# A change to a kernel

A Trainium2 kernel in raw Bass for eight cores. Each change is traced through the code before it is run; then its result is given, and at the end why.

## The inputs

From the reference program:

~~~python
kernel_name = 'mk_seq_postln_d1_jaxref_r4_085bc8'
~~~

The reference program's inputs, by name, type and shape, before any split over the cores:

~~~text
L0_attn_x: float32 [8, 1024, 256]
L0_attn_ln_gamma: float32 [256]
L0_attn_ln_beta: float32 [256]
L0_attn_Wq: float32 [256, 256]
L0_attn_bq: float32 [256]
L0_attn_Wk: float32 [256, 256]
L0_attn_bk: float32 [256]
L0_attn_Wv: float32 [256, 256]
L0_attn_bv: float32 [256]
L0_attn_Wo: float32 [256, 256]
L0_attn_bo: float32 [256]
L0_ffn_W_r: float32 [256, 256]
L0_ffn_W_k: float32 [256, 256]
L0_ffn_W_v: float32 [256, 256]
L0_ffn_mu_r: float32 [256]
L0_ffn_mu_k: float32 [256]
~~~

## The kernel

This version passes the check below. Parts that the changes do not touch are left out, as marked.

~~~python
from contextlib import ExitStack
# ... lines 2 to 8 stand in the diff
NCORES = 8
P = 128
L, D = 1024, 256
H, DH = 16, 16
HG = 4
NG = H // HG
NT = L // P
CH = 512
CT = CH // P
HALVES = L // CH
KC = D // P
PAIR = DH // 2
ROWS = PAIR * H
FEED = ((0, 2), (2, 4), (4, 6), (6, 7), (7, 8))
FEED_PLACE = ((0, 0), (1, 0), (0, 0), (1, 0), (1, 1))
BEFORE = {2: 0, 3: 1, 4: 1}
NE = len(FEED)
# ... lines 26 to 38 stand in the diff
GAMMA, BETA, BQ, BK, BV, MU_R, MU_K = range(len(VECTORS))
S1_BANKS, S2_BANKS, ACC, DENSE = (0, 1, 2), (3, 4, 5), 6, 7
N1, N2 = len(S1_BANKS), len(S2_BANKS)
STAGES = [(t0, t1, g) for t0, t1 in ((0, CT), (CT, CT + ET), (CT + ET, NT)) for g in range(NG)]
# ... lines 43 to 56 stand in the diff
    order = before[:1]
    for j in range(max(t0, t1 - t0)):
        order += diagonal[j:j + 1] + before[1 + j:2 + j]
    return [(j, max(0, j - t0) * P, j >= t0) for j in order]
ITEMS = [first_pass_items(t0, t1) for t0, t1, g in STAGES]
UNITS = [(n, *u) for n, (t0, t1, g) in enumerate(STAGES) for u in second_pass_units(t0, t1)]
WIDTH = [(STAGES[n][1] - STAGES[n][0]) * P - o for n, j, o, _ in UNITS]
# ... lines 64 to 70 stand in the diff
READY = [max(n for n, (t0, t1, g) in enumerate(STAGES) if t0 < FEED[e][1] <= t1) for e in range(NE)]
READ_BY = {"vproj": "vout", "oturn": "onorm", "aturn": "atT", "oproj": "y", "yturn": "y1T", "kproj": "relu", "rproj": "gate",
           "kv": "ff"}
def attention_order():
    steps, now = [], 30.0
    free = {"DVE": now, "ACT": now, "POOL": now, "SP": now}
    stacks = [[31.5 + 2.2 * g for g in range(NG)], [55 + 3 * g for g in range(NG)]]
    shifted, banks, opened = [1e9] * NS, {}, set()
    last_use = dict.fromkeys(range(1 + N1), 0.0)
    items = [(n, i) for n in range(NS) for i in range(len(ITEMS[n]))]
    item, entry, piece = 0, 0, 0
# ... lines 82 to 88 stand in the diff
    def cost(step):
        kind = step[0]
        return {"mturn": 0.1, "vproj": 0.9, "oturn": 0.45, "aturn": 0.45, "yturn": 0.45}.get(kind, 2.0)
    def feed_forward(e):
        half = (FEED[e][1] - FEED[e][0]) / ET
# ... lines 94 to 103 left out
    while item < len(items) or piece < len(PIECES) or chains or feed < NE:
# ... lines 105 to 118 left out
        chains = [c for c in chains if c[1]]
# ... lines 120 to 130 left out
        s1_open = len(s1_read) < N1 or s1_read[-N1] <= now
        n = items[item][0] if item < len(items) else 0
        if turns and s1_open:
            step = turns[0][1].pop(0)[0]
            steps.append(step)
# ... lines 136 to 149 stand in the diff
        elif piece < len(PIECES) and cut.get(PIECES[piece][0], 1e9) <= now:
            U, k = PIECES[piece]
# ... lines 152 to 154 left out
            if U == LAST_UNIT[UNITS[U][0]] and piece == LAST_PIECE[U] + 1:
                m = UNITS[U][0]
# ... lines 157 to 175 stand in the diff
            steps.append(step)
            now += cost(step)
# ... lines 178 to 184 left out
STEPS, DENSE_BANK = attention_order()
def slots(kinds, number):
    which = [s for s in STEPS if s[0] in kinds]
    return {s: (k % number, k // number) for k, s in enumerate(which)}
S1_SLOT = slots(("max", "mturn"), N1)
# ... lines 190 to 192 left out
    for step, b in DENSE_BANK.items():
# ... lines 194 to 196 left out
DENSE_SLOT = dense_slots()
def program(nc, x, vectors, wq, wk, wv, bo, wo, wr, wkk, wvv, cos, sin, out):
    ctx = ExitStack()
    with ctx:
        scope = [ctx]
        def sb(name, shape, dt=F32):
            return scope[-1].enter_context(nc.sbuf_tensor(name, shape, dt))
        def dram(name, shape, dt):
            return nc.dram_tensor(name, shape, dt, kind="Internal").ap()
        def sem(name):
# ... lines 207 to 235 stand in the diff
        NORM0, NORM1, NORM2 = 0, HALVES, HALVES + NE
        stats = sb("stats", [P, HALVES + 2 * NE, CT, 6])
# ... lines 238 to 249 left out
        late_q = sb("late_q", [P, 2, CH])
# ... lines 251 to 258 stand in the diff
        probs = sb("probs", [P, RING, HG, CH])
# ... lines 260 to 271 left out
        s_vectors, s_bo, s_ones = sem("vectors_loaded"), sem("bo_loaded"), sem("ones_rows_loaded")
        s_w = {n: sem(f"w_{n}_loaded") for n in weight}
        s_table = [sem(f"tables_loaded{u}") for u in range(HALVES)]
        s_written = [sem(f"parts_written{u}") for u in range(HALVES)]
        s_stack = [[sem(f"stack_loaded{u}{g}") for g in range(NG)] for u in range(HALVES)]
# ... lines 277 to 286 stand in the diff
        s_xn, s_turned, s_xnT = sem("x_normalised"), sem("x_turned"), sem("xnT_out")
        s_proj = {n: sem(f"{n}_projected") for n in "qk"}
        s_mul = {n: sem(f"{n}_products") for n in "qk"}
# ... lines 290 to 297 stand in the diff
        s2_filled = [sem(f"second_scores{s}") for s in range(N2)]
        s2_read = [sem(f"weights_made{s}") for s in range(N2)]
        s_highest, s_splitstep, s_split = sem("highest"), sem("max_split_steps"), sem("max_split")
        s_cut, s_pv = sem("diagonal_cut"), sem("values_summed")
        s_osum, s_orec, s_onorm = sem("sums_out"), sem("sums_reciprocal"), sem("attention_normalised")
# ... lines 303 to 318 left out
        def tokens(u):
            return slice(u * CH, (u + 1) * CH)
# ... lines 321 to 334 left out
        with nc.Block() as block:
            @block.sync
            def _(sp):
                def load_weight(n):
                    sp.dma_start(w_sb[n][:, :, :], weight[n].rearrange("(k p) n -> p k n", p=P)).then_inc(s_w[n], 16)
# ... lines 340 to 342 left out
                def load_tables(u):
# ... lines 344 to 371 stand in the diff
                load_weight("q")
                load_weight("o")
                sp.dma_start(bo_row[:, :], bo).then_inc(s_bo, 16)
                load_x(1)
                load_tables(0)
# ... lines 377 to 387 stand in the diff
                for step in STEPS:
# ... lines 389 to 393 left out
                    elif kind == "mwrite":
# ... lines 395 to 398 left out
                        sp.wait_ge(s1_read[slot], use + 1)
                        sp.dma_start(m_dram[n, 0:number], mturn[0:number, n % 2, :]).then_inc(s_mwrite[n], 16)
                    elif kind == "mload":
# ... lines 402 to 410 stand in the diff
                        sp.dma_start(out[step_tokens(e)].rearrange("(t p) d -> p t d", p=P), tiled(zo, e))\
                          .then_inc(s_out[e], 16)
                for e in range(NE):
                    sp.wait_ge(s_out[e], 16)
            @block.gpsimd
            def _(pool):
                constant = [0]
                def link(ins):
                    constant[0] += 1
                    ins.then_inc(s_const, 1)
                    pool.wait_ge(s_const, constant[0])
                variances = [0]
                def reciprocal_deviation(norm, i, tiles, moments, done):
# ... lines 424 to 427 left out
                        .then_inc(s_vare, 1)
# ... lines 429 to 471 stand in the diff
                    pool.tensor_tensor(dst[:, :, :], late_q[:, :, :],
                                       table[:, tokens(1)].unsqueeze(1).to_broadcast([P, 2, CH]), ALU.mult)\
# ... lines 474 to 487 stand in the diff
                    if kind == "cut":
                        U = step[1]
# ... lines 490 to 515 left out
            def _(dve):
# ... lines 517 to 535 left out
                def products(n, u, c):
# ... lines 537 to 542 left out
                    ins.then_inc(s_mul[n], 1)
                def rotate(n, u):
# ... lines 545 to 550 stand in the diff
                    moments(NORM0, u, src, CT, s_mv0)
# ... lines 552 to 557 stand in the diff
                rotate("k", 0)
                dve.wait_ge(s_rot["k"], 2)
# ... lines 560 to 582 stand in the diff
                    ins.then_inc(s_splitstep, 1)
                    dve.wait_ge(s_splitstep, splits[0])
                for step in STEPS:
                    kind = step[0]
                    if kind == "max":
# ... lines 588 to 591 left out
                        bank = banks[S1_BANKS[slot]]
# ... lines 593 to 608 stand in the diff
                        m = HG * (t1 - t0)
                        for i in range(max(0, len(ITEMS[n]) - N1), len(ITEMS[n])):
                            slot, use = S1_SLOT["max", n, i]
                            dve.wait_ge(s1_read[slot], use + 1)
# ... lines 613 to 616 left out
                    elif kind == "split":
# ... lines 618 to 620 left out
                        if n:
# ... lines 622 to 634 stand in the diff
                        slot, use = S1_SLOT["mturn", n]
# ... lines 636 to 642 stand in the diff
                        t0, t1, g = STAGES[n]
# ... lines 644 to 713 left out
            def _(act):
                def turn_out(u):
                    for k in range(KC):
                        act.wait_ge(s_turned, KC * u + k + 1)
# ... lines 718 to 730 stand in the diff
                        act.wait_ge(*filled(("vproj", t)))
                        act.activation(v_pad[:, t, :, 0:DH], bank_of(("vproj", t))[:, 0:D].rearrange("p (h d) -> p h d", h=H),
# ... lines 733 to 760 stand in the diff
                        i = step[1]
                        U, heads = ENTRIES[i]
                        w = WIDTH[U]
# ... lines 764 to 770 stand in the diff
                        n = step[1]
# ... lines 772 to 809 left out
            def _(pe):
# ... lines 811 to 829 left out
                def rows_times(bank, src, w, tiles=ET):
# ... lines 831 to 834 left out
                    return ins
# ... lines 836 to 843 stand in the diff
                for k in range(KC):
                    pe.matmul(banks[S2_BANKS[2]][:, 0:D], col[:, BV, k:k + 1].to_broadcast([P, P]), w_sb["o"][:, k, :],
                              start=(k == 0), stop=False)
                pe.matmul(banks[S2_BANKS[2]][:, 0:D], ones_row[:, :], bo_row[:, :], start=False, stop=True)\
# ... lines 848 to 854 stand in the diff
                project("q", 1)
# ... lines 856 to 858 left out
                def opened(step):
                    b, use = DENSE_SLOT[step]
                    if use:
                        pe.wait_ge(dense_read[b], use)
                    elif b:
                        pe.wait_ge(s1_read[b - 1], S1_USES[b - 1])
# ... lines 865 to 896 stand in the diff
                        U, heads = ENTRIES[i]
# ... lines 898 to 915 stand in the diff
                        g = STAGES[n][2]
# ... lines 917 to 1023 left out
~~~

## The check

Each version is built for the chip and then run in the instruction-level simulator with its race detector on. The run must end, and the outputs must be finite and agree with the reference within bounds. A version can fail by a data race, a semaphore race, a deadlock, NaN or inf, wrong values, a read of memory that it has not written, or a refusal by the build. The simulator fills memory that was never written with NaN and refuses most reads of bytes that still belong to an earlier tile.

## Change 1, to the kernel above

~~~diff
--- before.py
+++ after.py
@@ -2,7 +2,8 @@
 import concourse.bass as bass
 from concourse import mybir
 F32 = mybir.dt.float32
-BF16 = mybir.dt.bfloat16
+F16 = mybir.dt.float16
+I32 = mybir.dt.int32
 ALU = mybir.AluOpType
 ACT = mybir.ActivationFunctionType
 AX = mybir.AxisListType
@@ -26,13 +27,18 @@
 ET = max(t1 - t0 for t0, t1 in FEED)
 ST = ET * P
 EPS = 1e-5
-LOWEST = -3.0e38
-QPART = (0, 1, 2, 0, 1, 0)
-KPART = (0, 0, 0, 1, 1, 2)
+QPART = (0, 0, 1)
+KPART = (0, 1, 0)
 SLOTS = len(QPART)
-QRUNS = ((0, 3), (3, 2), (5, 1))
 STACK = SLOTS * DH
-SHIFT = 3
+SHIFT = 2
+HALF = P // 2
+PAIRS = H // 2
+GP = HG // 2
+MSCALE = 2.0 ** -14
+MASKED, SELECT = -65504.0, 32768.0
+TINY = 1e-30
+EXPONENT_MASK = 0x7F800000
 VW = 32
 RING = 4
 VECTORS = ("gamma", "beta", "bq", "bk", "bv", "mu_r", "mu_k")
@@ -43,14 +49,15 @@
 NS = len(STAGES)
 WARM = 36
 def packed(w):
-    n = max(1, min(HG, CH // w))
-    return [tuple(range(h, h + n)) for h in range(0, HG, n)]
+    if w <= CH // 2:
+        return [((0, 2), (1, 3))]
+    return [((0,), (1,)), ((2,), (3,))]
 def first_pass_items(t0, t1):
     out = []
     for t in range(t0, t1):
         for half in range(t // CT + 1):
             w = CH if half < t // CT else (t % CT + 1) * P
-            out += [(t, half, heads, w, half == t // CT) for heads in packed(w)]
+            out += [(t, half, heads, w, half == t // CT) for both in packed(w) for heads in both]
     return out
 def second_pass_units(t0, t1):
     before, diagonal = list(range(t0)), list(range(t0, t1))
@@ -64,7 +71,7 @@
 FIRST_UNIT = [min(U for U, u in enumerate(UNITS) if u[0] == n) for n in range(NS)]
 LAST_UNIT = [max(U for U, u in enumerate(UNITS) if u[0] == n) for n in range(NS)]
 DIAGONAL = [U for U, u in enumerate(UNITS) if u[3]]
-ENTRIES = [(U, heads) for U in range(len(UNITS)) for heads in packed(WIDTH[U])]
+ENTRIES = [(U, heads) for U in range(len(UNITS)) for both in packed(WIDTH[U]) for heads in both]
 LAST_ENTRY = [max(i for i, e in enumerate(ENTRIES) if e[0] == U) for U in range(len(UNITS))]
 PIECES = [(U, k) for U in range(len(UNITS)) for k in range(2 if WIDTH[U] > CH // 2 else 1)]
 LAST_PIECE = [max(i for i, p in enumerate(PIECES) if p[0] == U) for U in range(len(UNITS))]
@@ -82,7 +89,7 @@
     s1_read, s2_read, cut = [], [], {}
     normed, feed, ahead = [1e9] * NS, 0, set()
     chains = [[time, [(("write", n, 1, p), "SP", 0.6)]] for n, p, time in
-              (("k", 0, 31), ("q", 0, 36), ("k", 1, 38), ("k", 2, 40), ("q", 1, 47), ("q", 2, 48))]
+              (("k", 0, 31), ("k", 1, 33), ("q", 0, 36), ("q", 1, 40))]
     chains += [[now, [step for t in range(NT) for step in ((("vproj", t), "PE"), (("vout", t), "ACT", 0.3))]]]
     chains += [[60 + 8 * e, [(("x2", e), "POOL", 1.2 * (FEED[e][1] - FEED[e][0]))]] for e in range(NE)]
     chains += [[48 + 3 * g, [(("stack", 1, g), "SP", 2.0)]] for g in range(NG)]
@@ -136,14 +143,15 @@
             now += 0.1
             turns[0][0] = now + 0.15
             s1_read.append(now + 0.4)
-        elif item < len(items) and s1_open and all(stacks[u][STAGES[n][2]] <= now for u in range(STAGES[n][0] // CT + 1)):
-            _, i = items[item]
-            t, half, heads, w, _ = ITEMS[n][i]
-            steps.append(("max", n, i))
-            now += len(heads) * w / 2300
-            free["DVE"] = max(free["DVE"], now + 0.1) + len(heads) * (w / 960 + 0.075)
-            s1_read.append(free["DVE"] + 0.05)
-            item += 1
+        elif (item < len(items) and (len(s1_read) < N1 - 1 or s1_read[1 - N1] <= now)
+              and all(stacks[u][STAGES[n][2]] <= now for u in range(STAGES[n][0] // CT + 1))):
+            for _, i in items[item:item + 2]:
+                t, half, heads, w, _ = ITEMS[n][i]
+                steps.append(("max", n, i))
+                now += len(heads) * w / 4000
+                free["DVE"] = max(free["DVE"], now + 0.1) + len(heads) * w / 960 + 0.08
+                s1_read.append(free["DVE"] + 0.05)
+            item += 2
             if i == len(ITEMS[n]) - 1:
                 chains.append([free["DVE"], [(("highest", n), "DVE", 0.1), (("split", n), "DVE", 0.5), (("mturn", n), "PE"),
                                              (("mrow", n), "DVE", 0.2), (("mwrite", n), "SP", 0.3), (("mload", n), "SP", 0.3)]])
@@ -157,19 +165,19 @@
                 chains.append([now, [(("osum", m), "ACT", 0.5), (("oturn", m), "PE"), (("onorm", m), "DVE", 0.5)]])
                 if m + 1 < NS:
                     cut.update({V: max(cut[V], now + 0.7) for V in cut if V == FIRST_UNIT[m + 1]})
-        elif (entry < len(ENTRIES) and (len(s2_read) < N2 or s2_read[-N2] <= now)
+        elif (entry < len(ENTRIES) and (len(s2_read) < N2 - 1 or s2_read[1 - N2] <= now)
               and shifted[UNITS[ENTRIES[entry][0]][0]] <= now
               and (ENTRIES[entry][0] < RING or LAST_PIECE[ENTRIES[entry][0] - RING] < piece)):
-            U, heads = ENTRIES[entry]
-            steps.append(("weights", entry))
-            now += len(heads) * WIDTH[U] / 2300
-            free["ACT"] = max(free["ACT"], now + 0.1) + len(heads) * WIDTH[U] / 1200 + 0.06
-            s2_read.append(free["ACT"] + 0.05)
-            if entry == LAST_ENTRY[U]:
-                cut[U] = 1e9 if U in DIAGONAL else free["ACT"] + 0.1
-                if U in DIAGONAL:
-                    chains.append([free["ACT"], [(("cut", U), "POOL", 0.6)]])
-            entry += 1
+            for U, heads in ENTRIES[entry:entry + 2]:
+                steps.append(("weights", entry))
+                now += len(heads) * WIDTH[U] / 4600
+                free["ACT"] = max(free["ACT"], now + 0.1) + len(heads) * WIDTH[U] / 1200 + 0.1
+                s2_read.append(free["ACT"] + 0.05)
+                if entry == LAST_ENTRY[U]:
+                    cut[U] = 1e9 if U in DIAGONAL else free["ACT"] + 0.1
+                    if U in DIAGONAL:
+                        chains.append([free["ACT"], [(("cut", U), "POOL", 0.6)]])
+                entry += 1
         elif fills:
             step = fills[0][1].pop(0)[0]
             ahead.discard(step)
@@ -207,29 +215,39 @@
             return ctx.enter_context(nc.semaphore(name))
         banks = [ctx.enter_context(nc.psum_tensor(f"bank{i}", [P, CH], F32)) for i in range(8)]
         dense_bank = [banks[DENSE]] + [banks[b] for b in S1_BANKS]
-        q_dram = dram("q_parts", [HALVES, 3, 2, ROWS, CH], BF16)
-        k_dram = dram("k_parts", [HALVES, SLOTS, 2, ROWS, CH], BF16)
-        m_dram = dram("max_rows", [NS, SHIFT * HG * CT, P], BF16)
+        q_dram = dram("q_parts", [HALVES, SLOTS, 2, ROWS, CH], F16)
+        k_dram = dram("k_parts", [HALVES, SLOTS, 2, ROWS, CH], F16)
+        m_dram = dram("max_rows", [NS, SHIFT * HG * CT, P], F16)
         ident = sb("ident", [P, P])
-        ident16 = sb("ident16", [P, P], BF16)
-        causal = sb("causal", [P, CH], BF16)
+        ident16 = sb("ident16", [P, P], F16)
+        mask = sb("mask", [P, 2, 2, P], F16)
+        ones_square = sb("ones_square", [P, P])
         weight = {"k": wk, "q": wq, "v": wv, "o": wo, "kk": wkk, "r": wr, "vv": wvv}
         w_sb = {n: sb(f"w_{n}", [P, KC, D]) for n in weight}
         col = sb("col", [P, len(VECTORS), KC])
         bo_row = sb("bo_row", [1, D])
         bias = sb("bias", [P, D])
         ones_row = sb("ones_row", [1, P])
-        ones16 = sb("ones16", [SHIFT, CH], BF16)
+        ones16 = sb("ones16", [SHIFT, CH], F16)
         x_sb = sb("x_sb", [P, NT, D])
-        q_st = sb("q_stack", [P, H, L], BF16)
-        k_st = sb("k_stack", [P, H, L], BF16)
+        q_st = sb("q_stack", [P, PAIRS, L], F16)
+        k_st = sb("k_stack", [P, PAIRS, L], F16)
         v_pad = sb("v_padded", [P, NT, H, VW])
-        junk = sb("junk", [P, N1, CH], BF16)
+        squares = sb("squares", [P, D])
+        row_sum = sb("row_sum", [P, 2, KC])
+        col_square = sb("col_square", [P, 4, KC])
+        g_square = sb("g_square", [P, KC])
+        bound_part = sb("bound_part", [P, 2, 2 * KC + 1])
+        bound = sb("bound", [P, 2])
+        quarter = sb("quarter", [P, 2])
+        root = sb("root", [P, 2])
+        ratio = sb("ratio", [P, 1])
+        scale = sb("scale", [P, 2])
+        bq_scaled = sb("bq_scaled", [P, KC])
         mx = sb("mx", [P, 2, 2, HG * CT])
         mhigh = sb("mhigh", [P, 2, HG * CT])
-        mrest = sb("mrest", [P, HG * CT])
-        mparts = sb("mparts", [P, SHIFT * HG * CT], BF16)
-        mturn = sb("mturn", [SHIFT * HG * CT, 2, P], BF16)
+        mparts = sb("mparts", [P, SHIFT * HG * CT], F16)
+        mturn = sb("mturn", [SHIFT * HG * CT, 2, P], F16)
         osum = sb("osum", [P, 2, CH])
         orec = sb("orec", [P, NS, CT * HG])
         y1T = sb("y1T", [P, KC, L + 1])
@@ -251,8 +269,8 @@
         late_mulc = sb("late_mulc", [P, 2, CH])
         late_muls = sb("late_muls", [P, 2, CH])
         rot = {n: sb(f"rot_{n}", [P, 2, CH]) for n in "qk"}
-        rest = {n: sb(f"rest_{n}", [P, 2, CH]) for n in "qk"}
-        parts = {n: sb(f"parts_{n}", [P, HALVES, 3, 2, CH], BF16) for n in "qk"}
+        late_k = sb("late_k", [P, 2, CH])
+        parts = {n: sb(f"parts_{n}", [P, HALVES, 2, 2, CH], F16) for n in "qk"}
         scope.pop().close()
         scope.append(ExitStack())
         ctx.callback(scope[-1].close)
@@ -277,10 +295,15 @@
         s_mwrite = [sem(f"max_rows_written{n}") for n in range(NS)]
         s_mload = [sem(f"max_rows_loaded{n}") for n in range(NS)]
         s_out = [sem(f"out_written{e}") for e in range(NE)]
-        WRITTEN = 16 * 3 * 3
-        STACKED = 16 * (len(QRUNS) + 1)
-        s_const, s_ident, s_causal, s_vones = sem("constant_steps"), sem("ident_set"), sem("causal_set"), sem("v_ones_set")
-        s_onesrow, s_exponent, s_scaled, s_zero = sem("ones_set"), sem("exponent_set"), sem("q_weights_scaled"), sem("zero_set")
+        WRITTEN = 16 * 2 * 2 * 2
+        STACKED = 16 * 2 * 2
+        MLOADED = 16 * 2
+        s_const, s_ident, s_mask, s_vones = sem("constant_steps"), sem("ident_set"), sem("mask_set"), sem("v_ones_set")
+        s_onesrow, s_exponent, s_zero = sem("ones_set"), sem("exponent_set"), sem("zero_set")
+        s_maskcopy = sem("mask_copied")
+        s_squares, s_boundpart, s_boundsum = sem("weights_squared"), sem("bound_parts"), sem("bound_summed")
+        s_bound, s_root, s_scalestep, s_scale = sem("bound_out"), sem("bound_roots"), sem("scale_steps"), sem("scales")
+        s_bqscaled = sem("q_bias_scaled")
         s_bias, s_biasout, s_doubled, s_x2 = sem("bias_summed"), sem("bias_out"), sem("x_doubled"), sem("x2_made")
         s_stats, s_mv0, s_mv1, s_mv2 = sem("stats"), sem("mean_var0"), sem("mean_var1"), sem("mean_var2")
         s_vare, s_rdev0, s_rdev1, s_rdev2 = sem("var_eps"), sem("rdev0"), sem("rdev1"), sem("rdev2")
@@ -290,8 +313,7 @@
         s_late, s_latemul = sem("late_q_out"), sem("late_q_products")
         s_rot = {n: sem(f"{n}_rotated") for n in "qk"}
         s_high = {n: sem(f"{n}_high") for n in "qk"}
-        s_rest = {n: sem(f"{n}_rest") for n in "qk"}
-        s_middle = {n: sem(f"{n}_middle") for n in "qk"}
+        s_latek = sem("late_k_scaled")
         s_low = {n: sem(f"{n}_low") for n in "qk"}
         s1_filled = [sem(f"first_scores{s}") for s in range(N1)]
         s1_read = [sem(f"first_scores_read{s}") for s in range(N1)]
@@ -344,28 +366,24 @@
                     sp.dma_start(cos_sb[:, tokens(u)], cos[:, tokens(u)]).then_inc(s_table[u], 16)
                     sp.dma_start(sin_sb[:, tokens(u)], sin[:, tokens(u)]).then_inc(s_table[u], 16)
                 def write_part(n, u, part):
-                    made = (s_high, s_middle, s_low)[part][n]
-                    if n == "q":
-                        sp.wait_ge(made, 2 * u + 2)
-                        sp.dma_start(q_dram[u, part].rearrange("c p t -> p c t"), parts["q"][:, u, part])\
+                    made = (s_high, s_low)[part][n]
+                    kept, which = (q_dram, QPART) if n == "q" else (k_dram, KPART)
+                    held = [s for s in range(SLOTS) if which[s] == part]
+                    step = held[1] - held[0] if len(held) > 1 else 1
+                    for c in range(2):
+                        sp.wait_ge(made, 2 * u + c + 1)
+                        sp.dma_start(kept[u, held[0]:held[-1] + 1:step, c].rearrange("s p t -> p s t"),
+                                     parts[n][:, u, part, c].unsqueeze(1).to_broadcast([P, len(held), CH]))\
                           .then_inc(s_written[u], 16)
-                    else:
-                        s0, number = KPART.index(part), KPART.count(part)
-                        for c in range(2):
-                            sp.wait_ge(made, 2 * u + c + 1)
-                            sp.dma_start(k_dram[u, s0:s0 + number, c].rearrange("s p t -> p s t"),
-                                         parts["k"][:, u, part, c].unsqueeze(1).to_broadcast([P, number, CH]))\
-                              .then_inc(s_written[u], 16)
                 def load_stacks(u, g):
-                    heads = slice(g * HG, (g + 1) * HG)
+                    pairs = slice(g * GP, (g + 1) * GP)
                     sp.wait_ge(s_written[u], WRITTEN)
-                    sp.dma_start(k_st[0:STACK, heads, tokens(u)],
-                                 k_dram[u].rearrange("s c (r h) t -> (s c r) h t", h=H)[:, heads, :])\
-                      .then_inc(s_stack[u][g], 16)
-                    for s0, number in QRUNS:
-                        sp.dma_start(q_st[s0 * DH:(s0 + number) * DH, heads, tokens(u)],
-                                     q_dram[u, 0:number].rearrange("s c (r h) t -> (s c r) h t", h=H)[:, heads, :])\
-                          .then_inc(s_stack[u][g], 16)
+                    for odd in range(2):
+                        rows_of = slice(odd * HALF, odd * HALF + STACK)
+                        for stack, kept in ((k_st, k_dram), (q_st, q_dram)):
+                            sp.dma_start(stack[rows_of, pairs, tokens(u)],
+                                         kept[u].rearrange("s c (r h o) t -> o (s c r) h t", h=PAIRS, o=2)[odd, :, pairs, :])\
+                              .then_inc(s_stack[u][g], 16)
                 load_x(0)
                 sp.dma_start(col[:, :, :].rearrange("p n k -> p (n k)"), vectors).then_inc(s_vectors, 16)
                 load_weight("k")
@@ -377,11 +395,14 @@
                 load_weight("v")
                 load_tables(1)
                 sp.wait_ge(s_onesrow, 1)
-                sp.dma_start(k_st[STACK:STACK + SHIFT].rearrange("s h (u t) -> s (h u) t", t=CH),
-                             ones16[:, :].unsqueeze(1).to_broadcast([SHIFT, H * HALVES, CH])).then_inc(s_ones, 16)
+                for odd in range(2):
+                    sp.dma_start(k_st[odd * HALF + STACK:odd * HALF + STACK + SHIFT].rearrange("s h (u t) -> s (h u) t", t=CH),
+                                 ones16[:, :].unsqueeze(1).to_broadcast([SHIFT, PAIRS * HALVES, CH])).then_inc(s_ones, 16)
+                sp.wait_ge(s_mask, 2)
+                sp.dma_start(mask[HALF:P], mask[0:HALF]).then_inc(s_maskcopy, 16)
                 for n in ("kk", "r", "vv"):
                     load_weight(n)
-                for n, part in (("k", 0), ("k", 1), ("q", 0), ("k", 2), ("q", 1), ("q", 2)):
+                for n, part in (("k", 0), ("k", 1), ("q", 0), ("q", 1)):
                     write_part(n, 0, part)
                 for g in range(NG):
                     load_stacks(0, g)
@@ -402,9 +423,11 @@
                         n = step[1]
                         t0, t1, g = STAGES[n]
                         sp.wait_ge(s_mwrite[n], 16)
-                        sp.dma_start(q_st[STACK:STACK + SHIFT, g * HG:(g + 1) * HG, t0 * P:t1 * P],
-                                     m_dram[n, 0:SHIFT * HG * (t1 - t0)]
-                                     .rearrange("(s h t) n -> s h (t n)", s=SHIFT, h=HG)).then_inc(s_mload[n], 16)
+                        for odd in range(2):
+                            sp.dma_start(q_st[odd * HALF + STACK:odd * HALF + STACK + SHIFT, g * GP:(g + 1) * GP, t0 * P:t1 * P],
+                                         m_dram[n, 0:SHIFT * HG * (t1 - t0)]
+                                         .rearrange("(s h o t) n -> o s h (t n)", s=SHIFT, h=GP, o=2)[odd])\
+                              .then_inc(s_mload[n], 16)
                     elif kind == "out":
                         e = step[1]
                         sp.wait_ge(s_zo, e + 1)
@@ -429,43 +452,48 @@
                     pool.wait_ge(s_vare, variances[0])
                     pool.tensor_tensor(rdev[:, n, 0:tiles], vare[:, n, 0:tiles], exponent[:, 0:tiles], ALU.pow)\
                         .then_inc(done, 1)
-                def rest_part(n, u):
+                def low_part(n, u):
+                    scaled = late_k if n == "k" else rot["q"]
                     for c in range(2):
                         pool.wait_ge(s_high[n], 2 * u + c + 1)
-                        if u:
-                            pool.wait_ge(s_middle[n], 2 * (u - 1) + c + 1)
-                            pool.wait_ge(s_low[n], 2 * (u - 1) + c + 1)
-                        pool.tensor_tensor(rest[n][:, c, :], rot[n][:, c, :], parts[n][:, u, 0, c], ALU.subtract)\
-                            .then_inc(s_rest[n], 1)
-                def low_part(n, u):
-                    for c in range(2):
-                        pool.wait_ge(s_middle[n], 2 * u + c + 1)
-                        pool.wait_ge(s_rest[n], 2 * u + c + 1)
-                        pool.tensor_tensor(parts[n][:, u, 2, c], rest[n][:, c, :], parts[n][:, u, 1, c], ALU.subtract)\
+                        pool.tensor_tensor(parts[n][:, u, 1, c], scaled[:, c, :], parts[n][:, u, 0, c], ALU.subtract)\
                             .then_inc(s_low[n], 1)
                 pool.memset(exponent[:, :], -0.5).then_inc(s_exponent, 1)
                 link(pool.memset(ident[:, :], 0.0))
                 pool.affine_select(out=ident[:, :], in_=ident[:, :], compare_op=ALU.not_equal, fill=1.0,
                                    base=0, pattern=[[-1, P]], channel_multiplier=1).then_inc(s_ident, 1)
                 pool.memset(ones_row[:, :], 1.0)
-                pool.memset(ones16[:, :], 1.0).then_inc(s_onesrow, 1)
+                pool.memset(ones16[:, :], 1.0 / MSCALE).then_inc(s_onesrow, 1)
+                pool.memset(ones_square[:, :], 1.0)
+                pool.memset(quarter[:, 0:1], -0.25)
+                pool.memset(quarter[:, 1:2], 0.25)
+                link(pool.memset(bound_part[:, :, 2 * KC:], TINY))
                 pool.wait_ge(s_exponent, 1)
                 reciprocal_deviation(NORM0, 0, CT, s_mv0, s_rdev0)
-                pool.wait_ge(s_w["q"], 16)
                 pool.wait_ge(s_vectors, 16)
-                pool.tensor_scalar(col[:, BQ, :], col[:, BQ, :], DH ** -0.5, 1.0, ALU.mult, ALU.mult)
-                pool.tensor_scalar(w_sb["q"][:, :, :], w_sb["q"][:, :, :], DH ** -0.5, 1.0, ALU.mult, ALU.mult)\
-                    .then_inc(s_scaled, 1)
+                link(pool.tensor_tensor(col_square[:, :, :], col[:, 0:4, :], col[:, 0:4, :], ALU.mult))
+                link(pool.tensor_tensor(g_square[:, :], col_square[:, GAMMA, :], col_square[:, BETA, :], ALU.add))
+                pool.tensor_scalar(bound_part[:, :, KC:2 * KC], col_square[:, BQ:BK + 1, :], 1.0, 1.0, ALU.mult, ALU.mult)
+                pool.wait_ge(s_squares, 2 * KC)
+                for n in range(2):
+                    link(pool.tensor_tensor(bound_part[:, n, 0:KC], row_sum[:, n, :], g_square[:, :], ALU.mult))
+                pool.tensor_scalar(bound_part[:, :, 0:KC], bound_part[:, :, 0:KC], float(D), 1.0, ALU.mult, ALU.mult)\
+                    .then_inc(s_boundpart, 1)
+                pool.wait_ge(s_bound, 1)
+                pool.tensor_tensor(root[:, :], bound[:, :], quarter[:, :], ALU.pow).then_inc(s_root, 1)
                 reciprocal_deviation(NORM0, 1, CT, s_mv0, s_rdev0)
+                pool.wait_ge(s_scale, 1)
+                pool.tensor_tensor(bq_scaled[:, :], col[:, BQ, :], scale[:, 0:1].to_broadcast([P, KC]), ALU.mult)\
+                    .then_inc(s_bqscaled, 1)
+                link(pool.memset(mask[0:HALF], 0.0))
+                pool.affine_select(out=mask[0:HALF, 0], in_=mask[0:HALF, 0], compare_op=ALU.not_equal, fill=SELECT,
+                                   base=0, pattern=[[HALF, 2], [-1, P]], channel_multiplier=1).then_inc(s_mask, 1)
+                pool.affine_select(out=mask[0:HALF, 1], in_=mask[0:HALF, 1], compare_op=ALU.is_ge, fill=MASKED,
+                                   base=0, pattern=[[HALF, 2], [-1, P]], channel_multiplier=1).then_inc(s_mask, 1)
                 pool.memset(v_pad[:, :, :, DH:], 1.0).then_inc(s_vones, 1)
                 pool.wait_ge(s_ident, 1)
                 link(pool.tensor_copy(ident16[:, :], ident[:, :]))
-                link(pool.memset(causal[:, :], 0.0))
-                pool.affine_select(out=causal[:, CH - P:], in_=causal[:, CH - P:], compare_op=ALU.is_ge,
-                                   fill=LOWEST, base=0, pattern=[[-1, P]], channel_multiplier=1).then_inc(s_causal, 1)
                 pool.memset(y1T[:, :, 0:1], 0.0).then_inc(s_zero, 1)
-                rest_part("k", 0)
-                low_part("k", 0)
                 pool.wait_ge(s_late, 2)
                 pool.wait_ge(s_table[1], 32)
                 for table, dst in ((cos_sb, late_mulc), (sin_sb, late_muls)):
@@ -474,14 +502,12 @@
                         .then_inc(s_latemul, 1)
                 pool.wait_ge(s_latemul, 2)
                 pool.wait_ge(s_high["q"], 2)
-                pool.wait_ge(s_rest["q"], 2)
+                pool.wait_ge(s_low["q"], 2)
                 pool.tensor_tensor(rot["q"][:, 0, :], late_mulc[:, 0, :], late_muls[:, 1, :], ALU.subtract)\
                     .then_inc(s_rot["q"], 1)
                 pool.tensor_tensor(rot["q"][:, 1, :], late_muls[:, 0, :], late_mulc[:, 1, :], ALU.add)\
                     .then_inc(s_rot["q"], 1)
-                rest_part("k", 1)
                 low_part("k", 1)
-                rest_part("q", 1)
                 low_part("q", 1)
                 for step in STEPS:
                     kind = step[0]
@@ -545,6 +571,28 @@
                     dve.wait_ge(s_mul[n], 2 * u + 2)
                     dve.tensor_tensor(rot[n][:, 0, :], mulc[:, 0, :], muls[:, 1, :], ALU.subtract).then_inc(s_rot[n], 1)
                     dve.tensor_tensor(rot[n][:, 1, :], muls[:, 0, :], mulc[:, 1, :], ALU.add).then_inc(s_rot[n], 1)
+                def low_part(n):
+                    sigma = scale[:, 0:1] if n == "q" else scale[:, 1:2]
+                    for c in range(2):
+                        dve.wait_ge(s_rot[n], c + 1)
+                        dve.wait_ge(s_high[n], c + 1)
+                        dve.scalar_tensor_tensor(out=parts[n][:, 0, 1, c], in0=rot[n][:, c, :], scalar=sigma,
+                                                 in1=parts[n][:, 0, 0, c], op0=ALU.mult, op1=ALU.subtract)\
+                           .then_inc(s_low[n], 1)
+                def scales():
+                    dve.wait_ge(s_boundsum, 1)
+                    dve.tensor_reduce(bound[:, :], banks[S2_BANKS[2]][:, 0:2 * (2 * KC + 1)].rearrange("p (n j) -> p n j", n=2),
+                                      AX.X, ALU.add).then_inc(s_bound, 1)
+                    dve.wait_ge(s_root, 1)
+                    dve.scalar_tensor_tensor(out=ratio[:, :], in0=root[:, 0:1], scalar=DH ** -0.25, in1=root[:, 1:2],
+                                             op0=ALU.mult, op1=ALU.mult).then_inc(s_scalestep, 1)
+                    dve.wait_ge(s_scalestep, 1)
+                    dve.tensor_scalar(scale[:, 0:1].bitcast(I32), ratio[:, :].bitcast(I32), EXPONENT_MASK, None,
+                                      ALU.bitwise_and).then_inc(s_scalestep, 1)
+                    dve.wait_ge(s_scalestep, 2)
+                    dve.reciprocal(ratio[:, :], scale[:, 0:1]).then_inc(s_scalestep, 1)
+                    dve.wait_ge(s_scalestep, 3)
+                    dve.tensor_scalar(scale[:, 1:2], ratio[:, :], DH ** -0.5, 1.0, ALU.mult, ALU.mult).then_inc(s_scale, 1)
                 for u in range(HALVES):
                     src = x_sb[:, u * CT:(u + 1) * CT]
                     dve.wait_ge(s_x[u], 16)
@@ -552,6 +600,7 @@
                     if u:
                         dve.wait_ge(s_turned, KC * u)
                     normalise(NORM0, u, src, xn, CT, s_mv0, s_rdev0, s_xn)
+                scales()
                 dve.wait_ge(s_table[0], 32)
                 products("k", 0, 0)
                 products("k", 0, 1)
@@ -560,23 +609,13 @@
                 products("q", 0, 0)
                 products("q", 0, 1)
                 rotate("q", 0)
-                for c in range(2):
-                    dve.wait_ge(s_rot["q"], c + 1)
-                    dve.wait_ge(s_high["q"], c + 1)
-                    dve.tensor_tensor(rest["q"][:, c, :], rot["q"][:, c, :], parts["q"][:, 0, 0, c], ALU.subtract)\
-                       .then_inc(s_rest["q"], 1)
-                for c in range(2):
-                    dve.wait_ge(s_middle["q"], c + 1)
-                    dve.wait_ge(s_rest["q"], c + 1)
-                    dve.tensor_tensor(parts["q"][:, 0, 2, c], rest["q"][:, c, :], parts["q"][:, 0, 1, c], ALU.subtract)\
-                       .then_inc(s_low["q"], 1)
+                low_part("k")
+                low_part("q")
                 dve.wait_ge(s_table[1], 32)
                 products("k", 1, 0)
                 products("k", 1, 1)
                 dve.wait_ge(s_high["k"], 2)
-                dve.wait_ge(s_rest["k"], 2)
                 rotate("k", 1)
-                dve.wait_ge(s_causal, 1)
                 splits = [0]
                 def split_link(ins):
                     splits[0] += 1
@@ -593,16 +632,11 @@
                         dve.wait_ge(s1_filled[slot], use + 1)
                         if i == 0 and n >= 2:
                             dve.wait_ge(s_highest, n - 1)
-                        for k, h in enumerate(heads):
-                            at = h * (t1 - t0) + t - t0
-                            dst = mx[:, n % 2, half, at:at + 1]
-                            scores = bank[:, k * w:(k + 1) * w]
-                            if diagonal:
-                                ins = dve.tensor_tensor_reduce(junk[:, slot, k * w:(k + 1) * w], scores, causal[:, CH - w:],
-                                                               1.0, LOWEST, ALU.add, ALU.max, dst)
-                            else:
-                                ins = dve.tensor_reduce(dst, scores, AX.X, ALU.max)
-                        ins.then_inc(s1_read[slot], 1)
+                        tiles, number = t1 - t0, len(heads)
+                        at = heads[0] * tiles + t - t0
+                        dve.tensor_reduce(mx[:, n % 2, half, at:at + 2 * tiles * (number - 1) + 1:2 * tiles],
+                                          bank[:, 0:number * w].rearrange("p (h w) -> p h w", h=number), AX.X, ALU.max)\
+                           .then_inc(s1_read[slot], 1)
                     elif kind == "highest":
                         n = step[1]
                         t0, t1, g = STAGES[n]
@@ -622,13 +656,9 @@
                             slot, use = S1_SLOT["mturn", n - 1]
                             dve.wait_ge(s1_filled[slot], use + 1)
                         highest = mhigh[:, n % 2, 0:m]
-                        split_link(dve.tensor_scalar(mparts[:, 0:m], highest, -1.0, 1.0, ALU.mult, ALU.mult))
-                        dve.scalar_tensor_tensor(out=mrest[:, 0:m], in0=highest, scalar=-1.0, in1=mparts[:, 0:m],
-                                                 op0=ALU.mult, op1=ALU.subtract)
-                        split_link(dve.scalar_tensor_tensor(out=mparts[:, m:2 * m], in0=highest, scalar=-1.0,
-                                                            in1=mparts[:, 0:m], op0=ALU.mult, op1=ALU.subtract))
-                        dve.tensor_tensor(mparts[:, 2 * m:3 * m], mrest[:, 0:m], mparts[:, m:2 * m], ALU.subtract)\
-                           .then_inc(s_split, 1)
+                        split_link(dve.tensor_scalar(mparts[:, 0:m], highest, -MSCALE, 1.0, ALU.mult, ALU.mult))
+                        dve.scalar_tensor_tensor(out=mparts[:, m:2 * m], in0=highest, scalar=-MSCALE, in1=mparts[:, 0:m],
+                                                 op0=ALU.mult, op1=ALU.subtract).then_inc(s_split, 1)
                     elif kind == "mrow":
                         n = step[1]
                         number = SHIFT * HG * (STAGES[n][1] - STAGES[n][0])
@@ -636,7 +666,7 @@
                         dve.wait_ge(s1_filled[slot], use + 1)
                         if n >= 2:
                             dve.wait_ge(s_mwrite[n - 2], 16)
-                        dve.tensor_copy(mturn[0:number, n % 2, :], banks[S1_BANKS[slot]][0:number, 0:P // 2].bitcast(BF16))\
+                        dve.tensor_copy(mturn[0:number, n % 2, :], banks[S1_BANKS[slot]][0:number, 0:P // 2].bitcast(F16))\
                            .then_inc(s1_read[slot], 1)
                     elif kind == "onorm":
                         n = step[1]
@@ -718,13 +748,11 @@
                         act.activation(xnT[:, u, k, :], banks[(ACC, DENSE)[k]][:, :], ACT.Identity,
                                        bias=col[:, BETA, k:k + 1], scale=col[:, GAMMA, k:k + 1]).then_inc(s_xnT, 1)
                 def high(n, u):
+                    sigma = 1.0 if (n, u) == ("q", 1) else scale[:, 0:1] if n == "q" else scale[:, 1:2]
+                    act.wait_ge(s_scale, 1)
                     for c in range(2):
                         act.wait_ge(s_rot[n], 2 * u + c + 1)
-                        act.activation(parts[n][:, u, 0, c], rot[n][:, c, :], ACT.Identity).then_inc(s_high[n], 1)
-                def middle(n, u):
-                    for c in range(2):
-                        act.wait_ge(s_rest[n], 2 * u + c + 1)
-                        act.activation(parts[n][:, u, 1, c], rest[n][:, c, :], ACT.Identity).then_inc(s_middle[n], 1)
+                        act.activation(parts[n][:, u, 0, c], rot[n][:, c, :], ACT.Identity, scale=sigma).then_inc(s_high[n], 1)
                 def values_out(tiles):
                     act.wait_ge(s_vones, 1)
                     for t in tiles:
@@ -733,28 +761,32 @@
                                        ACT.Identity).then_inc(dense_read[DENSE_SLOT["vproj", t][0]], 1)
                 act.wait_ge(s_exponent, 1)
                 act.activation(warm[:, :], exponent[:, 0:1], ACT.Exp)
+                for n, name in enumerate("qk"):
+                    act.wait_ge(s_w[name], 16)
+                    for k in range(KC):
+                        if n or k:
+                            act.wait_ge(s_squares, n * KC + k)
+                        act.activation(squares[:, :], w_sb[name][:, k, :], ACT.Square, accum_out=row_sum[:, n, k:k + 1])\
+                           .then_inc(s_squares, 1)
                 act.wait_ge(s_vectors, 16)
                 turn_out(0)
                 act.wait_ge(s_bias, 1)
                 act.activation(bias[:, :], banks[S2_BANKS[2]][:, 0:D], ACT.Identity).then_inc(s_biasout, 1)
                 high("k", 0)
                 turn_out(1)
-                middle("k", 0)
                 high("q", 0)
-                middle("q", 0)
-                act.wait_ge(s_scaled, 1)
+                act.wait_ge(s_bqscaled, 1)
                 for c in range(2):
                     act.wait_ge(s_proj["q"], 2 + c + 1)
-                    act.activation(late_q[:, c, :], banks[S2_BANKS[c]][:, :], ACT.Identity, bias=col[:, BQ, c:c + 1])\
-                       .then_inc(s_late, 1)
+                    act.activation(late_q[:, c, :], banks[S2_BANKS[c]][:, :], ACT.Identity, bias=bq_scaled[:, c:c + 1],
+                                   scale=scale[:, 0:1]).then_inc(s_late, 1)
+                for c in range(2):
+                    act.wait_ge(s_rot["k"], 2 + c + 1)
+                    act.activation(late_k[:, c, :], rot["k"][:, c, :], ACT.Identity, scale=scale[:, 1:2]).then_inc(s_latek, 1)
                 high("k", 1)
-                values_out(range(0, 1))
-                values_out(range(1, 3))
+                values_out(range(0, 3))
                 high("q", 1)
-                values_out(range(3, 5))
-                middle("k", 1)
-                values_out(range(5, 8))
-                middle("q", 1)
+                values_out(range(3, 8))
                 for step in STEPS:
                     kind = step[0]
                     if kind == "weights":
@@ -764,7 +796,7 @@
                         act.wait_ge(s2_filled[i % N2], i // N2 + 1)
                         if U >= RING:
                             act.wait_ge(s_pv, LAST_PIECE[U - RING] + 1)
-                        act.activation(probs[:, U % RING, heads[0]:heads[-1] + 1, 0:w],
+                        act.activation(probs[:, U % RING, heads[0]:heads[-1] + 1:2, 0:w],
                                        banks[S2_BANKS[i % N2]][:, 0:w * len(heads)]
                                        .rearrange("p (h t) -> p h t", h=len(heads)), ACT.Exp).then_inc(s2_read[i % N2], 1)
                     elif kind == "osum":
@@ -836,8 +868,12 @@
                 pe.wait_ge(s_ident, 1)
                 for _ in range(WARM):
                     pe.transpose(banks[S2_BANKS[2]][:, 0:P], ident[:, :], ident[:, :])
+                pe.wait_ge(s_boundpart, 1)
+                pe.matmul(banks[S2_BANKS[2]][:, 0:2 * (2 * KC + 1)], ones_square[:, :],
+                          bound_part[:, :, :].rearrange("p n j -> p (n j)"), start=True, stop=True).then_inc(s_boundsum, 1)
                 turn(0)
                 pe.wait_ge(s_w["o"], 16)
+                pe.wait_ge(s_bound, 1)
                 pe.wait_ge(s_bo, 16)
                 pe.wait_ge(s_vectors, 16)
                 pe.wait_ge(s_onesrow, 1)
@@ -848,7 +884,7 @@
                   .then_inc(s_bias, 1)
                 pe.wait_ge(s_w["k"], 16)
                 project("k", 0)
-                pe.wait_ge(s_scaled, 1)
+                pe.wait_ge(s_w["q"], 16)
                 project("q", 0)
                 turn(1)
                 project("k", 1)
@@ -865,32 +901,55 @@
                     return dense_bank[b]
                 def fill_done(step):
                     return dense_filled[DENSE_SLOT[step][0]]
-                stacks = set()
+                stacks, masked = set(), []
                 for step in STEPS:
                     kind = step[0]
                     if kind == "max":
                         n, i = step[1:]
-                        t, half, heads, w, _ = ITEMS[n][i]
+                        if i % 2:
+                            continue
+                        t, half, _, w, diagonal = ITEMS[n][i]
                         g = STAGES[n][2]
-                        slot, use = S1_SLOT[step]
                         for u in range(t // CT + 1):
                             if (u, g) not in stacks:
                                 stacks.add((u, g))
                                 pe.wait_ge(s_stack[u][g], STACKED)
-                        if use:
-                            pe.wait_ge(s1_read[slot], use)
-                        for k, h in enumerate(heads):
-                            ins = pe.matmul(banks[S1_BANKS[slot]][:, k * w:(k + 1) * w],
-                                            q_st[0:STACK, g * HG + h, t * P:(t + 1) * P],
-                                            k_st[0:STACK, g * HG + h, half * CH:half * CH + w], start=True, stop=True)
-                        ins.then_inc(s1_filled[slot], 1)
+                        if diagonal and not masked:
+                            masked.append(True)
+                            pe.wait_ge(s_mask, 2)
+                            pe.wait_ge(s_maskcopy, 16)
+                        both = []
+                        for odd in range(2):
+                            slot, use = S1_SLOT["max", n, i + odd]
+                            both.append((odd * HALF, slot, ITEMS[n][i + odd][2]))
+                            if use:
+                                pe.wait_ge(s1_read[slot], use)
+                        number = len(both[0][2])
+                        for k in range(number):
+                            for base, slot, heads in both:
+                                pair = g * GP + heads[k] // 2
+                                ins = pe.matmul(banks[S1_BANKS[slot]][:, k * w:(k + 1) * w],
+                                                q_st[base:base + STACK, pair, t * P:(t + 1) * P],
+                                                k_st[base:base + STACK, pair, half * CH:half * CH + w],
+                                                start=(k == 0), stop=(not diagonal), skip_group_check=True)
+                                if k == number - 1 and not diagonal:
+                                    ins.then_inc(s1_filled[slot], 1)
+                        for j in range(2 if diagonal else 0):
+                            for base, slot, heads in both:
+                                area = banks[S1_BANKS[slot]][:, 0:number * w].rearrange("p (h w) -> p h w", h=number)
+                                ins = pe.matmul(area[:, :, w - P + j * HALF:w], mask[base:base + HALF, 0, j, :],
+                                                mask[base:base + HALF, 1, j, j * HALF:].unsqueeze(1)
+                                                .to_broadcast([HALF, number, P - j * HALF]),
+                                                start=False, stop=(j == 1), skip_group_check=True)
+                                if j:
+                                    ins.then_inc(s1_filled[slot], 1)
                     elif kind == "mturn":
                         n = step[1]
                         number = SHIFT * HG * (STAGES[n][1] - STAGES[n][0])
                         slot, use = S1_SLOT[step]
                         pe.wait_ge(s_split, n + 1)
                         pe.wait_ge(s1_read[slot], use)
-                        pe.transpose(banks[S1_BANKS[slot]][0:number, 0:P // 2].bitcast(BF16), mparts[:, 0:number],
+                        pe.transpose(banks[S1_BANKS[slot]][0:number, 0:P // 2].bitcast(F16), mparts[:, 0:number],
                                      ident16[:, :]).then_inc(s1_filled[slot], 1)
                     elif kind == "weights":
                         i = step[1]
@@ -898,18 +957,25 @@
                         n, j, o, _ = UNITS[U]
                         t0, t1, g = STAGES[n]
                         w = WIDTH[U]
+                        if i % 2:
+                            continue
                         if U == FIRST_UNIT[n]:
-                            pe.wait_ge(s_mload[n], 16)
+                            pe.wait_ge(s_mload[n], MLOADED)
                         if i == 0:
-                            pe.wait_ge(s_ones, 16)
+                            pe.wait_ge(s_ones, 32)
                             pe.wait_ge(s_late, 2)
-                        if i >= N2:
-                            pe.wait_ge(s2_read[i % N2], i // N2)
-                        for k, h in enumerate(heads):
-                            ins = pe.matmul(banks[S2_BANKS[i % N2]][:, k * w:(k + 1) * w],
-                                            k_st[0:STACK + SHIFT, g * HG + h, j * P:(j + 1) * P],
-                                            q_st[0:STACK + SHIFT, g * HG + h, t0 * P + o:t1 * P], start=True, stop=True)
-                        ins.then_inc(s2_filled[i % N2], 1)
+                        for e in (i, i + 1):
+                            if e >= N2:
+                                pe.wait_ge(s2_read[e % N2], e // N2)
+                        for k in range(len(heads)):
+                            for odd in range(2):
+                                bank = banks[S2_BANKS[(i + odd) % N2]]
+                                base, pair = odd * HALF, g * GP + heads[k] // 2
+                                ins = pe.matmul(bank[:, k * w:(k + 1) * w],
+                                                k_st[base:base + STACK + SHIFT, pair, j * P:(j + 1) * P],
+                                                q_st[base:base + STACK + SHIFT, pair, t0 * P + o:t1 * P], start=True, stop=True)
+                                if k == len(heads) - 1:
+                                    ins.then_inc(s2_filled[(i + odd) % N2], 1)
                     elif kind == "pv":
                         U, part = step[1:]
                         n, j, o, diagonal = UNITS[U]
~~~

### Trace

1. Hunks in order.
- Constants: F16 and I32 replace BF16; QPART and KPART now have 3 slots, STACK is 48, SHIFT is 2; HALF, PAIRS, GP, MSCALE, MASKED, SELECT, TINY and EXPONENT_MASK are new.
- `packed` and the item and entry lists: heads now come in even/odd pairs.
- Scheduler: pairs of `max` and `weights` steps, and fewer write chains.
- Buffers: half-height stacks `q_st` and `k_st`, `mask`, `ones_square`, `bound*`, `root`, `ratio`, `scale`, `late_k`; `rest`, `junk`, `mrest` and `causal` go.
- Semaphores: WRITTEN 128, STACKED 64, MLOADED 32; new `s_mask`, `s_squares`, `s_boundpart`, `s_boundsum`, `s_bound`, `s_root`, `s_scale`, `s_bqscaled`, `s_latek`.
- SP: part writes, stack loads, ones rows, mask copy, max rows.
- Pool: bound arithmetic, masks, `low_part`.
- DVE: `low_part`, `scales()`, one reduce per `max`, a two-part split.
- ACT: squares, scaled `high`, `late_k`.
- PE: the bound matmul, row-tiled pairs, mask matmuls.

2. Does WRITTEN agree with its increments? `write_part` issues two DMAs (c = 0, 1) for each of 2 tensors and 2 parts: 8 × 16 = 128. For part 0, KPART (0,1,0) gives held [0, 2] and the slice `0:3:2`; part 1 gives `1:2:1`. For Q, (0,0,1) gives `0:2:1` and `2:3:1`. All three slots are written before `load_stacks` reads them. It then issues 2 × 2 DMAs, and STACKED is 64. The count holds.

3. Do the stack rows match the heads? A part row is r·16 + head. `"s c (r h o) t -> o (s c r) h t"` makes head = 2h + o, and (s c r) gives 3·2·8 = 48 rows. PE picks `pair = g * GP + heads[k] // 2`, with base 0 for heads 0 and 2 and base 64 for heads 1 and 3. Max rows use `(s h o t)`, the order `at = heads[0] * tiles + t - t0` writes, with stride `2 * tiles` for the second head. Rows 48–49 and 112–113 come from two DMAs, and MLOADED is 32. Head indexing is consistent.

4. Do two row tiles meet in one PSUM bank? The Trainium skill's PSUM page says TensorE writes from different row tiles of one tiling mode into one bank and quadrant collide. Paired `max` steps are appended back to back, so their slots k and k+1 modulo 3 differ. The mask matmul of base 64 goes to the odd head's own bank. Reuse waits `s1_read[slot] >= use`. The `weights` pair uses i % 3 and (i+1) % 3, and both entries wait on `s2_read`. No collision is visible.

5. Does the mask do its job? `mask[p,0,j,q]` is 32768 where q = p + 64j, and `mask[p,1,j,key]` is -65504 where key > p + 64j. For j = 1 only keys from 64 are written. The product is about -2.1e9 on forbidden keys and 0 otherwise. `start=(k == 0)` clears the bank's bits, k = 1 lands on clear bits and overwrites, and the mask matmuls then add. The lower half waits `s_mask >= 2` for its copy, and PE waits 16 on the copy. Values are as intended.

6. Can the bound chain finish? Its members by engine:
- ACT: four Square activations, each waiting on weights and on earlier squares; `s_squares` reaches 4.
- Pool: `reciprocal_deviation(NORM0, 0, ...)`, then `pool.wait_ge(s_squares, 2 * KC)` (4), then `s_boundpart` becomes 1.
- PE: after the warm-up, `pe.wait_ge(s_boundpart, 1)`, the matmul, and `s_boundsum` becomes 1.
- DVE: `scales()` waits `s_boundsum`, reduces, and increments `s_bound`.

Up to `s_boundsum` nothing blocks. The remaining question is when DVE reaches `scales()`.

7. DVE order by hand. `for u in range(HALVES)` runs two trips and `scales()` stands after it at loop level.
- u = 0: wait `s_x[0]`, moments, `normalise(NORM0, 0, ..., s_mv0, s_rdev0, s_xn)`. Pool supplied the first deviation before any bound work, so this passes.
- u = 1: wait `s_x[1]`, moments, `dve.wait_ge(s_turned, KC * u)` with value 2. PE's `turn(0)` follows the bound matmul and needs only `s_xn` from u = 0, so this passes too.
- Then `normalise(NORM0, 1, ...)`, which takes `s_rdev0` for the second deviation. Its body is left out, but `rdev` is an operand of the normalisation and the semaphore is handed to it for that.

8. Who supplies the second deviation? In Pool the order is now:
`pool.wait_ge(s_bound, 1)`
`pool.tensor_tensor(root[:, :], ...)`
`reciprocal_deviation(NORM0, 1, CT, s_mv0, s_rdev0)`
Pool's sequencer stops at the wait, so the second `s_rdev0` increment is not issued until `s_bound` is 1. The only increment of `s_bound` is the reduce in `scales()`, after DVE's loop. DVE stands in trip u = 1 waiting for that same deviation. Pool waits for DVE and DVE waits for Pool.

9. Is there another way out of the cycle? `s_bound` has no other producer in the printed code, and `reciprocal_deviation(NORM0, 1` occurs once. Before the change this call followed only the weight and vector loads, which depend on no engine. PE passes `turn(0)` and then stops at `pe.wait_ge(s_bound, 1)`; ACT stops at the bias or at `s_scale`. No engine can release the pair. The cycle does not depend on timing.

10. Remaining places. Space: `q_st` and `k_st` fall from 32 KiB to 16 KiB per partition each, so growth is not a concern. `late_k` and the u = 1 highs are ordered by ACT's sequence and `s_high` 3 and 4. The rewrite of `rot["q"]` waits `s_high` and `s_low` at 2. The max in two fp16 parts has an absolute error near 2^-11, and that shift cancels in the softmax. The immediate 1/MSCALE = 16384 fits fp16. The integer AND goes through bitcasts, for which the raw-bit mode of VectorE is exact. `skip_group_check` is a builder argument whose handling is not printed.

11. Weighing. The Pool/DVE cycle over `s_bound` and `s_rdev0` is met on every schedule, early in the run and before any attention step. A soft point is the unseen body of `normalise`, whose arguments show the semaphore it consumes. A refusal by the build over a new operand is a small remaining possibility. The forecast is a deadlock.

Verdict before the run: it deadlocks (chance of passing: 4 in 100).

### Result

The version deadlocked.

~~~text
DeadlockException: Deadlock detected!
simulate(): machine quiescent with 20 timeline(s) still parked — deadlock:
  core 0 I-1296: parked on SemWait { wait: SyncWait { sync_type: semaphore, id: 169, ant_name: Some("bias_summed"), wait_mode: sem_ge_imm, wait_value: Some(1), wait_reg: None }, receive_overhead_ns: 8 }
  core 0 I-1963: parked on SemWait { wait: SyncWait { sync_type: semaphore, id: 164, ant_name: Some("bound_out"), wait_mode: sem_ge_imm, wait_value: Some(1), wait_reg: None }, receive_overhead_ns: 12 }
  core 0 I-252: parked on SemWait { wait: SyncWait { sync_type: semaphore, id: 164, ant_name: Some("bound_out"), wait_mode: sem_ge_imm, wait_value: Some(1), wait_reg: None }, receive_overhead_ns: 35 }
  core 0 I-503: parked on SemWait { wait: SyncWait { sync_type: semaphore, id: 178, ant_name: Some("rdev0"), wait_mode: sem_ge_imm, wait_value: Some(2), wait_reg: None }, receive_overhead_ns: 7 }
[cut]
~~~

## Trying a fix

Steps 8 and 9 found this cycle: the printed part of the cut message shows two waits on bound_out for 1 and one on rdev0 for 2. Pool must issue the second deviation before waiting on s_bound; placed after s_boundpart, it also leaves PE's bound matmul unhindered.

~~~diff
--- before.py
+++ after.py
@@ -480,7 +480,7 @@
                 pool.tensor_scalar(bound_part[:, :, 0:KC], bound_part[:, :, 0:KC], float(D), 1.0, ALU.mult, ALU.mult)\
                     .then_inc(s_boundpart, 1)
+                reciprocal_deviation(NORM0, 1, CT, s_mv0, s_rdev0)
                 pool.wait_ge(s_bound, 1)
                 pool.tensor_tensor(root[:, :], bound[:, :], quarter[:, :], ALU.pow).then_inc(s_root, 1)
-                reciprocal_deviation(NORM0, 1, CT, s_mv0, s_rdev0)
                 pool.wait_ge(s_scale, 1)
                 pool.tensor_tensor(bq_scaled[:, :], col[:, BQ, :], scale[:, 0:1].to_broadcast([P, KC]), ALU.mult)\
~~~

The second deviation needs only DVE's moments for u = 1, which stand before DVE's wait on s_turned. DVE can then finish normalise, reach scales() and raise s_bound, which frees Pool and PE. No count or buffer changes. The remaining risk is a second fault in the scale chain, the row-tiled matmuls or the masks, which this early deadlock hid; the printed waits there appear complete, so passing is more likely than not. Chance of passing: 77 in 100.

The patched version passed the check.

The run confirms that the swap cures the cycle: Pool raises the second deviation before it waits for `s_bound`. No wait or count is removed, and no part of the change is given up; the root still follows DVE's reduce. That `reciprocal_deviation` "needs only DVE's moments" rests partly on left-out lines. The try's "must" is too strong: by the printed order, `scales()` could instead move ahead of DVE's second trip (not run). The call could also stand before Pool's wait on `s_squares` (not run). The patched version was not run on a chip.

## Why change 1 failed

The rule is in the code: each engine works its own stream in order and stands at an unmet `wait_ge`, so an increment behind that wait cannot be issued before the wait is satisfied. If the engine that must satisfy the wait first needs that increment, neither goes on.

In the kernel before the change no `s_bound` wait stood ahead of the second deviation.

A chip would hang as well (not run): the hang page of the Trainium skill lists unsatisfiable semaphore waits among the usual causes.

The trace in hindsight. The forecast was right. Steps 7 and 8 decided it.

One statement in step 9 is false: "this call followed only the weight and vector loads, which depend on no engine". Before the change it also followed `reciprocal_deviation(NORM0, 0, CT, s_mv0, s_rdev0)`, which is handed DVE's `s_mv0`. The conclusion stands, because that count comes from DVE's first trip.

Step 7's "before any bound work" is also false as worded: Pool's memsets of `ones_square`, `quarter` and `bound_part` stand ahead of the first `reciprocal_deviation`. They wait for nothing from DVE, so the first deviation still passes.

Step 7 rested on the left-out bodies of `normalise` and PE's `turn`. The wait on `rdev0` with value 2 settles both: DVE had passed `s_turned` and consumes that semaphore. Step 9's "the bias or at `s_scale`" is settled as the bias, by `bias_summed`.

The closures in steps 2 to 5, and those in step 10 on ordering and on values, apart from the immediate 1/MSCALE, lie past the stall. The patched version ran through those lines and passed, which agrees with them as a whole but tests none of them alone. Step 10's point on space was met by the build, which went through. The trace named no second fault, and the patched version showed none.

To carry over. When a change inserts a wait into one engine's stream, list the increments that stand behind it there, and check that the engine producing the awaited count does not need one of them earlier in its own order, directly or through another engine, with loops unrolled.
